# A change to a kernel

A Trainium2 kernel in raw Bass. Each change is traced through the code before it is run; then its result is given, and at the end why.

## The inputs

From the reference program:

~~~python
kernel_name = 'mk_early_fusion_d1_tok_img768_r4_62c36d'
~~~

The reference program's inputs, by name, type and shape:

~~~text
x: float32 [4, 32, 128, 128]
txt: float32 [4, 128, 192]
L0_tok_conv_w: float32 [128, 32, 8, 8]
L0_tok_conv_b: float32 [128]
L0_tok_ln1_g: float32 [2, 128]
L0_tok_ln1_b: float32 [2, 128]
L0_tok_qkv_w: float32 [2, 128, 1536]
L0_tok_out_w: float32 [2, 512, 128]
L0_tok_out_b: float32 [2, 128]
L0_tok_ln2_g: float32 [2, 128]
L0_tok_ln2_b: float32 [2, 128]
L0_tok_ff1_w: float32 [2, 128, 512]
L0_tok_ff1_b: float32 [2, 512]
L0_tok_ff2_w: float32 [2, 512, 128]
L0_tok_ff2_b: float32 [2, 128]
L0_tok_lnf_g: float32 [128]
L0_tok_lnf_b: float32 [128]
L0_tok_head_w: float32 [128, 192]
L0_tok_head_b: float32 [192]
L0_attn_g: float32 [512, 512]
L0_attn_attention_mask: float32 [1, 512]
L0_attn_Wq: float32 [192, 192]
L0_attn_bq: float32 [192]
L0_attn_Wv: float32 [192, 192]
L0_attn_bv: float32 [192]
L0_ffn_norm_scale: float32 [192]
L0_ffn_gate_w: float32 [16, 192]
L0_ffn_gate_b: float32 [16]
L0_ffn_mlp1_w: float32 [16, 768, 192]
L0_ffn_mlp1_b: float32 [16, 768]
L0_ffn_mlp2_w: float32 [16, 192, 384]
L0_ffn_mlp2_b: float32 [16, 192]
~~~

## The kernel

This version passes the check below. Parts that the changes do not touch are left out, as marked.

~~~python
import concourse.bass as bass
from concourse import mybir
from contextlib import ExitStack
import math
P = 128
NB, NPIX, D, KT = 4, 256, 128, 16
NT_IMG = NB * NPIX // P
LAYERS, INNER, HD, MLP = 2, 512, 64, 512
NPAIR = INNER // P
C, NH, DH = 192, 12, 16
NT = 12
KEYB = 12
QS = 1536
CB = C - P
QG = 4
QW = QS // QG
STK = 52
STKW = 68
ROW2 = 64
E, TOPK, FF = 16, 4, 384
BUCKET = QS + P
BIAS_BANK = (3, 4, 5, 0, 1, 2)
SPARE = E * BUCKET
MT = (TOPK * QS - E) // P + E
NSPARE = MT - TOPK * NT
COMB = C
TOKEN = C + E
RW = C + E + 1
DUMP = NT * P
LANE = [("conv", 0)]
# ... lines 31 to 33 left out
FIRST_LANE = LANE + [("S0", 0), ("S1", 0), ("S2", 0)]
TEXT_LANE = [("N", 0), ("PT", 0), ("PP", 0)]
def schedule():
    lanes = [(len(LANE) - 5 + i, TEXT_LANE, None, (6 * i + 2, 6 * i + 5)) for i in range(2)]
    lanes += [(b, LANE if b else FIRST_LANE, b, (3 * b, 3 * b + 1)) for b in range(NB)]
    return [(*lane[slot - start], b, tiles) for slot in range(len(LANE) + NB - 1)
            for start, lane, b, tiles in lanes if 0 <= slot - start < len(lane)]
NORMS = ("conv", "C", "D2", "H", "N")
ACC_JOBS = {"conv": 2, "A": 2, "K": 1, "C": 2, "D2": 2, "H": 2, "PP": 2}
ACT_JOBS = {"T": 1, "A": 2, "D1": 2, "PT": 1}
TOK_ACC = sum(ACC_JOBS.get(_s, 0) for _s, *_ in schedule())
def fusion_kernel(nc, patches, conv_w, cols, rows, qkv_w, out_w, ff1_w, ff2_w, head_w, txt,
                  wqv_a, wqv_b, gate_a, gate_b, nscale, w1_a, w1_b, w2, b2, out, xs):
    f32, f16, i32, u32 = mybir.dt.float32, mybir.dt.float16, mybir.dt.int32, mybir.dt.uint32
    ALU, ACT, AX = mybir.AluOpType, mybir.ActivationFunctionType, mybir.AxisListType
    ctx = ExitStack()
    with ctx:
        def sb(name, shape, dt=f32):
            return ctx.enter_context(nc.sbuf_tensor(name, shape, dt))
        def sem(name):
            return ctx.enter_context(nc.semaphore(name))
        ps = ctx.enter_context(nc.psum_tensor("ps", [P, 8 * 512], f32))
        def bank(i):
            return ps[:, i * 512:(i + 1) * 512]
        big = sb("big", [P, E * 2 * 768 + E * 3 * C])
        at = [0]
        def carve(n):
            at[0] += n
            return big[:, at[0] - n:at[0]]
# ... lines 63 to 78 left out
        mid = sb("mid", [P, 8448 + NH * STKW])
        probs = [mid[:, i * QS:(i + 1) * QS] for i in range(3)]
        ab = mid[:, 3 * QS:5 * QS].bitcast(f16)
        keysT, keysT2 = [[ab[p0:p0 + STK, (2 * i) * QS:(2 * i + 1) * QS] for i in range(2)] for p0 in (0, ROW2)]
        qrysT, qrysT2 = [[ab[p0:p0 + STK, (2 * i + 1) * QS:(2 * i + 2) * QS] for i in range(2)] for p0 in (0, ROW2)]
        vhead = [mid[:, 5 * QS + i * KEYB * 32:5 * QS + (i + 1) * KEYB * 32]
                 .rearrange("p (k d) -> p k d", k=KEYB) for i in range(2)]
        stk = mid[:, 5 * QS + 2 * KEYB * 32:5 * QS + 2 * KEYB * 32 + NH * STKW].bitcast(f16)
        key_tok = stk[:, 0:NH * STKW].rearrange("p (h c) -> p h c", h=NH)
        qry_tok = stk[:, NH * STKW:2 * NH * STKW].rearrange("p (h c) -> p h c", h=NH)
        x_res = mid[:, 0:1024].rearrange("p (t d) -> p t d", t=NT_IMG)
        x_nrm = mid[:, 1024:2048].rearrange("p (t d) -> p t d", t=NT_IMG)
        ctx_bd = mid[:, 2048:4096].rearrange("p (b k d) -> p b k d", b=NB, k=NPAIR)
        ctx_w = mid[:, 4096:6144].rearrange("p (b k d) -> p b k d", b=NB, k=NPAIR)
# ... lines 93 to 117 left out
        v_dram = nc.dram_tensor("v_dram", (QS, C), f32, kind="Internal").ap()
# ... lines 119 to 121 left out
        ident = sb("ident", [P, P])
        ident16 = sb("ident16", [P, P], f16)
        ones = sb("ones", [P, P])
        tri = sb("tri", [P, P])
        zero_rows = sb("zero_rows", [P, RW])
        gatea_sb = sb("gatea_sb", [P, E])
        gateb_sb = sb("gateb_sb", [CB + 1, E])
# ... lines 129 to 165 left out
        top_i = sb("top_i", [P, 8], u32)
        top_f = sb("top_f", [P, TOPK])
        onehot = sb("onehot", [P, TOPK, E])
        mask = sb("mask", [P, E])
        seen = sb("seen", [P, E])
        slot_e = sb("slot_e", [P, E])
        slot_oh = sb("slot_oh", [P, TOPK, E])
        comb_all = sb("comb_all", [P, NT, E])
# ... lines 174 to 184 left out
        consts_ready = sem("consts_ready")
# ... lines 186 to 198 left out
        scores_ready, probs_ready, probs_used = sem("scores_ready"), sem("probs_ready"), sem("probs_used")
        stack_ready, tr_ready, tr_taken = sem("stack_ready"), sem("tr_ready"), sem("tr_taken")
# ... lines 201 to 207 left out
        t_ready, mask_ready, slots_ready, rows_out = (sem("t_ready"), sem("mask_ready"), sem("slots_ready"),
                                                      sem("rows_out"))
# ... lines 210 to 222 left out
        combT_psum, combT_ready = sem("combT_psum"), sem("combT_ready")
        bias_psum, bias_added = sem("bias_psum"), sem("bias_added")
        out_init, plan_consts = sem("out_init"), sem("plan_consts")
        NCONST = 18
        TR7 = 7
        def tr_base(r):
            return r * TR7 + 6
        def held_wait(eng, s, value):
            if not isinstance(value, int):
                value = eng.snap(value)
                eng.wait_ge(consts_ready, NCONST)
            eng.wait_ge(s, value)
        class Chain:
            def __init__(self, eng, s):
                self.eng, self.sem, self.base, self.n = eng, s, 0, 0
            def __call__(self, ins, held=False):
                self.n += 1
                ins.then_inc(self.sem, 1)
                (held_wait if held else type(self.eng).wait_ge)(self.eng, self.sem, self.base + self.n)
            def rebase(self, base):
                self.base, self.n = base, 0
        DVE_STEPS = 22
        POOL_STEPS = 2
        SP_PADS, ACT_PADS = range(0, 10), range(10, E)
        def pad_bucket(eng, e):
            first = eng.value_load(pad0_i[0:1, e:e + 1], min_val=0, max_val=SPARE - 2 * P)
            eng.dma_start(xs[bass.ds(first, 2 * P), :].rearrange("(t p) c -> p t c", p=P),
                          zero_rows[:].unsqueeze(1).broadcast_to([P, 2, RW])).then_inc(pads_out, 16)
        block = ctx.enter_context(nc.Block())
        @block.sync
        def _(sp):
# ... lines 254 to 257 left out
            for dst, src, s in ((rows_sb, rows[:, 0:5 * D].broadcast_to([P, 5 * D]), rows_in), (cols_sb[:], cols, cols_in),
# ... lines 259 to 262 left out
                                (headb_sb, rows[:, 5 * D:5 * D + C].broadcast_to([P, C]), headb_in)):
                sp.dma_start(dst, src).then_inc(s, 16)
            for dst, src in ((wqva_sb, wqv_a), (wqvb_sb, wqv_b), (gatea_sb[:], gate_a), (gateb_sb[:], gate_b),
                             (nscale_sb[:], nscale.broadcast_to([P, C]))):
                sp.dma_start(dst, src).then_inc(small_in, 16)
            for b in range(NB):
                sp.dma_start(h_res[:, 3 * b + 2, :], txt[b]).then_inc(small_in, 16)
# ... lines 270 to 277 left out
            sp.wait_ge(v_out, 16 * NT)
            sp.dma_start(qv[:, :, C:2 * C], v_dram.rearrange("(t h) c -> t h c", h=NH)).then_inc(v_in, 16)
            sp.wait_ge(acc_taken, TOK_ACC)
            for e in range(0, E, 4):
# ... lines 282 to 290 left out
            def load_rows(j, r, free=True):
                if free:
                    sp.wait_ge(x_read, j - 1)
                    sp.wait_ge(x_copied, j - 1)
                row = sp.value_load(row_i[0:1, bass.ds(j, 1)], min_val=0, max_val=SPARE + (NSPARE - 1) * P)
                sp.dma_start(xt[r], xs[bass.ds(row, P), :]).then_inc(x_in[r], 16)
            load_rows(0, 0, False)
            load_rows(1, 1, False)
# ... lines 299 to 303 left out
        def _(pool):
            step = Chain(pool, pool_step)
            nc.gpsimd.memset(ident[:], 0.0).then_inc(consts_ready, 1)
            nc.gpsimd.memset(ident16[:], 0.0).then_inc(consts_ready, 1)
            nc.gpsimd.memset(ones[:], 1.0).then_inc(consts_ready, 1)
            pool.wait_ge(consts_ready, 3)
            nc.gpsimd.affine_select(out=ident[:], in_=ident[:], compare_op=ALU.not_equal, fill=1.0, base=0,
                                    pattern=[[-1, P]], channel_multiplier=1).then_inc(consts_ready, 1)
            nc.gpsimd.affine_select(out=ident16[:], in_=ident16[:], compare_op=ALU.not_equal, fill=1.0, base=0,
                                    pattern=[[-1, P]], channel_multiplier=1).then_inc(consts_ready, 1)
            nc.gpsimd.affine_select(out=tri[:], in_=ones[:], compare_op=ALU.is_gt, fill=0.0, base=0,
                                    pattern=[[1, P]], channel_multiplier=-1).then_inc(consts_ready, 1)
            nc.gpsimd.memset(zero_rows[:], 0.0).then_inc(consts_ready, 1)
            nc.gpsimd.memset(phalf[:], 0.5).then_inc(consts_ready, 1)
            nc.gpsimd.memset(nhalf[:], -0.5).then_inc(consts_ready, 1)
            nc.gpsimd.memset(mid[:, 2048:4096], 0.0).then_inc(consts_ready, 1)
            nc.gpsimd.memset(seen[:], 0.0).then_inc(consts_ready, 1)
            nc.gpsimd.memset(euler[:], math.e).then_inc(consts_ready, 1)
            for dst, pat, per_partition in ((iota_e, [[1, E]], 0), (bucket0, [[BUCKET, E]], 0), (token_no, [[P, NT]], 1)):
                nc.gpsimd.iota(dst[:], pattern=pat, base=0, channel_multiplier=per_partition,
                               allow_small_or_imprecise_dtypes=True).then_inc(consts_ready, 1)
            for i, dst in enumerate((hnT[0], hnT[1], tT)):
                pool.wait_ge(consts_ready, NCONST - 3 + i)
                nc.gpsimd.memset(dst[CB:CB + 1, P:2 * P], 1.0).then_inc(consts_ready, 1)
            pool.wait_ge(consts_ready, NCONST)
            step(nc.gpsimd.iota(zero_rows[:, TOKEN:RW].bitcast(u32), pattern=[[0, 1]], base=DUMP, channel_multiplier=1))
            pool.dma_start(xs[SPARE:SPARE + NSPARE * P, :].rearrange("(t p) c -> p t c", p=P),
# ... lines 331 to 334 left out
            def ln_rstd(i, n):
                pool.wait_ge(mv_ready, i + 1)
                step(nc.gpsimd.tensor_scalar(vps[:, 0:n], mv[:, 0:n, 1], 1e-5, None, ALU.add))
                nc.gpsimd.tensor_tensor(rstd[:, 0:n], vps[:, 0:n], nhalf[:, 0:n], ALU.pow).then_inc(rstd_ready, 1)
            def norm_root(n):
                pool.wait_ge(ss_ready, n + 1)
                nc.gpsimd.tensor_tensor(nrm[:], ss[:], phalf[:, 0:NH], ALU.pow).then_inc(nrm_ready, 1)
            norms, qs = 0, 0
            for stage, l, b, _ in schedule():
                if stage == "S0":
                    nc.gpsimd.memset(key_tok[:, :, 50:52], -0.5).then_inc(consts_ready, 1)
                    for part in (key_tok, qry_tok):
                        nc.gpsimd.memset(part[:, :, STK:STKW], 0.0).then_inc(consts_ready, 1)
                    nc.gpsimd.memset(qry_tok[:, :, 48:50], -0.5).then_inc(consts_ready, 1)
                    norm_root(0)
                if stage == "S1":
# ... lines 351 to 373 left out
            def head_v(n, r):
                nc.gpsimd.tensor_copy(vhead[r][:, :, 0:DH], qv[:, :, bass.ds(n * DH + C, DH)]).then_inc(vhead_ready, 1)
            def route(r, par):
                pool.wait_ge(onrm_ready, r + 1)
                hr = h_res[:, bass.ds(r, 1), :].rearrange("p a c -> p (a c)")
                nc.gpsimd.tensor_tensor(hr, hr, o_nrm[:], ALU.add).then_inc(h_ready, 1)
            def route2(r, par):
                hr = h_res[:, bass.ds(r, 1), :].rearrange("p a c -> p (a c)")
                held_wait(pool, lmv_ready, r + 1)
                step(nc.gpsimd.tensor_scalar(vps[:, 0:1], mv[:, 0, 1:2], 1e-5, None, ALU.add))
                nc.gpsimd.tensor_tensor(rstd[:, 0:1], vps[:, 0:1], nhalf[:, 0:1], ALU.pow).then_inc(lrstd_ready, 1)
                held_wait(pool, ms_ready, r + 1)
                step(nc.gpsimd.tensor_scalar(mse[:], ms[:], 1.0 / C, 1e-5, ALU.mult, ALU.add))
                nc.gpsimd.tensor_tensor(rms[:], mse[:], nhalf[:, 0:1], ALU.pow).then_inc(rms_ready, 1)
                nc.gpsimd.tensor_tensor(hr, hr, ln[:], ALU.add).then_inc(base_ready, 1)
            def scatter(r, par):
                held_wait(pool, gd_ready, r + 1)
                nc.gpsimd.tensor_tensor(wexp[:], euler[:], gd[:], ALU.pow).then_inc(wexp_ready, 1)
                if isinstance(r, int) and r == NT - 1:
                    pool.wait_ge(pads_out, 16 * E)
                held_wait(pool, slots_ready, r + 1)
                for k in range(TOPK):
                    nc.gpsimd.indirect_dma_start(
                        xs[:, :], bass.IndirectOffsetOnAxis(ap=slot_u[:, k:k + 1], axis=0),
                        t_row[:], None).then_inc(rows_out, 16)
# ... lines 399 to 430 left out
            def expert(j, r, added=None):
                if added is not None:
                    pool.wait_ge(y_out, added * 16)
                    pool.wait_ge(y_psum, added + 1)
                pool.wait_ge(sig_ready, j + 1)
                pool.wait_ge(prod_ready, j + 1)
                nc.gpsimd.tensor_tensor(actv[r], prod[r], sig[r], ALU.mult).then_inc(actv_ready, 1)
            def add_rows(j, r):
                held_wait(pool, y_ready2, j + 1)
                nc.gpsimd.indirect_dma_start(
                    out[:, :], bass.IndirectOffsetOnAxis(ap=tok_idx[r], axis=0), yt[r], None,
                    compute_op=ALU.add).then_inc(y_out, 16)
# ... lines 443 to 461 left out
        def _(pe):
            acc, acts, kts = [0], [0], [0]
            def acc_job():
                if acc[0] >= 2:
                    pe.wait_ge(acc_taken, acc[0] - 1)
                acc[0] += 1
                return bank((acc[0] - 1) % 2)
            def act_job():
                if acts[0] >= 2:
                    pe.wait_ge(act_taken, acts[0] - 1)
                acts[0] += 1
                return bank(2 + (acts[0] - 1) % 2)
            b7 = bank(7)
            b7h = bank(7).bitcast(f16)
            def stacks(g, n, job):
                if not isinstance(job, int) or job:
                    pe.wait_ge(tr_taken, job)
                if g == 0:
                    pe.wait_ge(stack_ready, n + 1)
                for s in range(8):
                    k = 8 * g + s
                    src = key_tok[:, k, :] if k < NH else qry_tok[:, k - NH, :]
                    last = nc.tensor.transpose(b7h[0:STKW, s * P:(s + 1) * P], src, ident16[:])
                last.then_inc(tr_ready, 1)
            pe.wait_ge(consts_ready, NCONST)
            trks, trqs, ctxws = 0, 0, 0
            norms, qs = 0, 0
            norm_of, t_job, kt_of, v_job, trk_of, trq_of, ctx_job, ctxw_of, hid_job, pt_of = ({} for _ in range(10))
            for stage, l, b, tiles in schedule():
# ... lines 491 to 632 left out
                if stage == "S2":
                    pe.wait_ge(trk_taken, trks)
                    pe.wait_ge(ctxw_taken, ctxws)
                    for g in range(3):
                        stacks(g, 0, g)
                if stage in NORMS:
                    norms += 1
                    norm_of[b] = norm_of[tiles] = norms
            SETS = [ps[:, 0:QS], ps[:, QS:2 * QS]]
            oacc = bank(6)
            def scores(n_par, kb, s):
                if s is not None:
                    pe.wait_ge(probs_ready, s)
                for c, keys, qrys, row in ((0, keysT, qrysT, 0), (1, keysT2, qrysT2, ROW2), (2, keysT, qrysT, 0)):
                    last = nc.tensor.matmul(SETS[kb % 2][:, c * 512:(c + 1) * 512], keys[n_par][:, kb * P:(kb + 1) * P],
                                            qrys[n_par][:, c * 512:(c + 1) * 512], start=True, stop=True,
                                            tile_position=(row, 0))
                last.then_inc(scores_ready, 1)
            def weighted(n, par, kb):
                if kb == 0:
                    pe.wait_ge(vhead_ready, n + 1)
                    pe.wait_ge(oacc_ready, n)
                pe.wait_ge(probs_ready, n * KEYB + (kb + 1))
                for g in range(QG):
                    last = nc.tensor.matmul(oacc[32 * g:32 * g + 32, 0:QW], vhead[par][:, kb, :],
                                            probs[kb % 3][:, g * QW:(g + 1) * QW], start=(kb == 0),
                                            stop=(kb == KEYB - 1), tile_position=(0, 32 * g))
                last.then_inc(probs_used, 1)
            def out_transpose(r, job):
                pe.wait_ge(tr_taken, job)
                pe.wait_ge(oacc_ready, r + 1)
                for c in range(3):
                    last = nc.tensor.transpose(b7[:, c * P:(c + 1) * P], o_acc[:, c * P:(c + 1) * P], ident[:])
                last.then_inc(tr_ready, 1)
            def t_transpose(r, par, job):
                pe.wait_ge(tr_taken, job)
                pe.wait_ge(t_ready, r + 1)
                nc.tensor.transpose(b7[:, 0:P], t_row[:, 0:P], ident[:])
                nc.tensor.transpose(b7[0:CB, P:2 * P], t_row[:, P:C], ident[:]).then_inc(tr_ready, 1)
            def logits(job):
                pe.wait_ge(tr_taken, job)
                nc.tensor.matmul(b7[:, 0:E], tT[:, 0:P], gatea_sb[:], start=True, stop=False)
                nc.tensor.matmul(b7[:, 0:E], tT[0:CB + 1, P:2 * P], gateb_sb[:], start=False, stop=True).then_inc(tr_ready, 1)
            def ranks(r, job):
                pe.wait_ge(tr_taken, job)
                pe.wait_ge(mask_ready, r + 1)
                nc.tensor.matmul(b7[:, 0:E], tri[:], mask[:], start=True, stop=False)
                nc.tensor.matmul(b7[:, 0:E], ones[:], seen[:], start=False, stop=True).then_inc(tr_ready, 1)
            def counts(tiles, job):
                pe.wait_ge(tr_taken, job)
                pe.wait_ge(slots_ready, tiles)
                nc.tensor.matmul(b7[:, 0:E], ones[:], seen[:], start=True, stop=True).then_inc(tr_ready, 1)
            def pe_head(n, r, par, first, last):
                base = 3 if first else tr_base(r)
                for kb in range(KEYB):
                    if kb + 2 < KEYB:
                        scores(par, kb + 2, n * KEYB + (kb + 1))
                    elif not last:
                        if kb + 2 == KEYB:
                            pe.wait_ge(tr_taken, base + (3 if first else 4))
                        scores(1 - par, kb + 2 - KEYB, n * KEYB + (kb + 1))
                    weighted(n, par, kb)
                    if first:
                        if kb in (5, 7, 9):
                            stacks((kb - 5) // 2, n + 1, base + (kb - 5) // 2)
                    elif not last:
                        if kb == 1: out_transpose(r, base)
                        if kb == 2: stacks(0, n + 1, base + 1)
                        if kb == 4: stacks(1, n + 1, base + 2)
                        if kb == 5: stacks(2, n + 1, base + 3)
                        if kb == 7: t_transpose(r, 1 - par, base + 4)
                        if kb == 8: logits(base + 5)
                        if kb == 10: ranks(r, base + 6)
                    else:
                        if kb == 1: out_transpose(r, base)
                        if kb == 4: t_transpose(r, 1 - par, base + 1)
                        if kb == 5: logits(base + 2)
                        if kb == 6: ranks(r, base + 3)
                        if kb == 7: counts(NT - 1, base + 4)
            pe.wait_ge(acc_taken, TOK_ACC)
            pe.wait_ge(tr_taken, 3)
            scores(0, 0, None)
            scores(0, 1, None)
            pe_head(0, None, 0, True, False)
# ... lines 717 to 727 left out
            def weighted_bias(pair):
                for s in range(2):
                    t = 2 * pair + s
                    last = nc.tensor.matmul(bank(BIAS_BANK[pair])[:, s * C:s * C + C], combT[:, t * P:(t + 1) * P], b2_sb,
                                            start=True, stop=True)
                last.then_inc(bias_psum, 1)
# ... lines 734 to 746 left out
            weighted_bias(5)
            pe.wait_ge(tr_taken, base + 5)
            pe.wait_ge(plan_cols_ready, 1)
            for c in range(2):
                last = nc.tensor.matmul(b7[0:1, c * P:(c + 1) * P], plan_cols[:, c:c + 1], ident[:], start=True, stop=True)
            last.then_inc(tr_ready, 1)
            pe.wait_ge(w_in, 16 * 12)
            pe.wait_ge(plan_ready, 1)
            pe.wait_ge(tr_taken, base + 6)
            pe.wait_ge(bias_added, NT // 2)
            def x_transpose(j, r, n_loaded):
                pe.wait_ge(x_in[r], n_loaded)
                o = bank(7 * r)
                nc.tensor.transpose(o[:, 0:P], xt[r][:, 0:P], ident[:])
                nc.tensor.transpose(o[0:CB, P:2 * P], xt[r][:, P:C], ident[:]).then_inc(x_read, 1)
            def mlp1(j, r, wait=True):
                ex = pe.value_load(ej_i[0:1, bass.ds(j, 1)], min_val=0, max_val=E - 1)
                pe.wait_ge(xT_ready, j + 1)
                if wait:
                    pe.wait_ge(lin_ready, j - 1)
                for half in range(2):
                    o = bank(1 + 2 * half + r)[:, 0:FF]
                    nc.tensor.matmul(o, xtT[r][:, 0:P], w1a_sb[:, bass.ds(ex * 768 + half * FF, FF)], start=True, stop=False)
                    nc.tensor.matmul(o, xtT[r][0:CB + 1, P:2 * P], w1b_sb[0:CB + 1, bass.ds(ex * 768 + half * FF, FF)],
                                     start=False, stop=True).then_inc(h_done, 1)
            def act_transpose(j, r, wait=True):
                pe.wait_ge(actv_ready, j + 1)
                if wait:
                    pe.wait_ge(aT_ready, j)
                for c in range(3):
                    last = nc.tensor.transpose(bank(5)[:, c * P:(c + 1) * P], actv[r][:, c * P:(c + 1) * P], ident[:])
                last.then_inc(aT_psum, 1)
            def mlp2(j, r, wait=True):
                ex = pe.value_load(ej_i[0:1, bass.ds(j, 1)], min_val=0, max_val=E - 1)
                pe.wait_ge(aT_ready, j + 1)
                if wait:
                    pe.wait_ge(y_sb, j)
                for c in range(3):
                    last = nc.tensor.matmul(bank(6)[:, 0:C], actT[r][:, c * P:(c + 1) * P],
                                            w2_sb[:, bass.ds((ex * 3 + c) * C, C)], start=(c == 0), stop=(c == 2))
                last.then_inc(y_psum, 1)
# ... lines 788 to 826 left out
        def _(act):
            acts = [0]
            def act_job():
                acts[0] += 1
                act.wait_ge(act_ready, acts[0])
                return bank(2 + (acts[0] - 1) % 2)
# ... lines 833 to 875 left out
            SETS = [ps[:, 0:QS], ps[:, QS:2 * QS]]
            def act_head(n):
                for kb in range(KEYB):
                    act.wait_ge(scores_ready, n * KEYB + (kb + 1))
                    if not isinstance(n, int) or n * KEYB + kb >= 3:
                        act.wait_ge(probs_used, n * KEYB + kb - 2)
                    nc.scalar.activation(probs[kb % 3], SETS[kb % 2], ACT.Exp, scale=0.5).then_inc(probs_ready, 1)
                    if kb == 0 and not (isinstance(n, int) and n == 0):
                        sums_copy(n)
            def sums_copy(n):
                act.wait_ge(probs_used, n * KEYB)
                nc.scalar.activation(o_acc[:], bank(6)[:, 0:QW], ACT.Identity).then_inc(oacc_ready, 1)
# ... lines 888 to 899 left out
            def x_copy(j, r):
                ex = act.value_load(ej_i[0:1, bass.ds(j, 1)], min_val=0, max_val=E - 1)
                act.wait_ge(x_read, j + 1)
                o = bank(7 * r)
                nc.scalar.activation(xtT[r][:, 0:P], o[:, 0:P], ACT.Identity)
                nc.scalar.activation(xtT[r][0:CB, P:2 * P], o[0:CB, P:2 * P], ACT.Identity).then_inc(xT_ready, 1)
                nc.scalar.activation(w_all[:, bass.ds(j, 1)], xt[r][:, bass.ds(ex + COMB, 1)], ACT.Identity)
                nc.scalar.activation(tok_all[:, bass.ds(j, 1)], xt[r][:, TOKEN:RW].bitcast(u32),
                                     ACT.Identity).then_inc(x_copied, 1)
            def sigmoid(j, r):
                act.wait_ge(glu_ready, j + 1)
                nc.scalar.activation(sig[r], glu[r], ACT.Sigmoid, scale=1.702).then_inc(sig_ready, 1)
            def y_tile(j, r, wait=True):
                act.wait_ge(y_psum, j + 1)
                if wait:
                    act.wait_ge(y_out, j * 16 - 16)
                act.wait_ge(x_copied, j + 1)
                nc.scalar.activation(yt[r], bank(6)[:, 0:C], ACT.Identity, scale=w_all[:, bass.ds(j, 1)]).then_inc(y_sb, 1)
                nc.scalar.activation(tok_idx[r], tok_all[:, bass.ds(j, 1)], ACT.Identity).then_inc(y_ready2, 1)
# ... lines 919 to 949 left out
        def _(dve):
            step = Chain(dve, dve_step)
            acc, lns = [0], [0]
            def acc_job():
                acc[0] += 1
                dve.wait_ge(acc_ready, acc[0])
                return bank((acc[0] - 1) % 2)
# ... lines 957 to 969 left out
            def image_norm(b):
                layer_norm([x_res[:, 2 * b + s, :] for s in range(2)], [x_nrm[:, 2 * b + s, :] for s in range(2)])
            b7 = bank(7)
            b7h = bank(7).bitcast(f16)
            def heads(ap):
                return ap.rearrange("p (h d) -> p h d", h=NH)
            def per_head(ap):
                return ap.unsqueeze(2).broadcast_to([P, NH, DH])
            def prep_squares(n):
                qh = qv[:, bass.ds(n, 1), 0:C].rearrange("p a c -> p (a c)")
                step(nc.vector.tensor_tensor(sq[:], qh, qh, ALU.mult))
                nc.vector.reduce_sum(ss[:], heads(sq[:]), AX.X).then_inc(ss_ready, 1)
            def prep(n):
                qh = qv[:, bass.ds(n, 1), 0:C].rearrange("p a c -> p (a c)")
                dve.wait_ge(nrm_ready, n + 1)
                step(nc.vector.tensor_scalar(nrmc[:], nrm[:], 1e-12, None, ALU.max))
                step(nc.vector.reciprocal(rn[:], nrmc[:]))
                step(nc.vector.tensor_tensor(heads(qn[:]), heads(qh), per_head(rn[:]), ALU.mult))
                nc.vector.tensor_copy(key_tok[:, :, 0:16], heads(qn[:]))
                step(nc.vector.tensor_tensor(sq[:], qn[:], qn[:], ALU.mult))
                nc.vector.tensor_tensor(key_tok[:, :, 32:48], heads(qn[:]), key_tok[:, :, 0:16], ALU.subtract)
                step(nc.vector.reduce_sum(aa[:], heads(sq[:]), AX.X))
                nc.vector.tensor_copy(key_tok[:, :, 16:32], key_tok[:, :, 0:16])
                step(nc.vector.tensor_copy(key_tok[:, :, 48:49], aa[:].unsqueeze(2)))
                nc.vector.tensor_copy(qry_tok[:, :, 0:16], key_tok[:, :, 0:16])
                nc.vector.tensor_copy(qry_tok[:, :, 32:48], key_tok[:, :, 0:16])
                nc.vector.tensor_copy(qry_tok[:, :, 16:32], key_tok[:, :, 32:48])
                step(nc.vector.tensor_tensor(key_tok[:, :, 49:50], aa[:].unsqueeze(2), key_tok[:, :, 48:49], ALU.subtract))
                nc.vector.tensor_copy(qry_tok[:, :, 50:52], key_tok[:, :, 48:50]).then_inc(stack_ready, 1)
            def stack_copy(g, par, job):
                dve.wait_ge(tr_ready, job + 1)
                src = b7h[0:STK, :].rearrange("p (s n) -> p s n", s=8)
                def heads_of(t, order):
                    return t[par].rearrange(order, h=NH)
                lo, hi = 8 * g, 8 * g + 8
                nk = max(0, min(hi, NH) - lo)
                copies = []
                if nk:
                    copies += [(heads_of(t, "p (h t) -> p h t")[:, lo:lo + nk, :], src[:, 0:nk, :]) for t in (keysT, keysT2)]
                if nk < 8:
                    copies += [(heads_of(qrysT, "p (h t) -> p h t")[:, lo + nk - NH:hi - NH, :], src[:, nk:8, :])]
                if g == 2:
                    copies += [(heads_of(qrysT2, "p (h t) -> p h t")[:, 4:8, :], src[:, 0:4, :])]
                for dst, part in copies:
                    last = nc.vector.tensor_copy(dst, part)
                last.then_inc(tr_taken, 1)
            dve.wait_ge(rows_in, 16)
            kts, qs, trqs, ctxws, biases, acts, pt_job = 0, 0, 0, 0, 0, 0, 0
            kt_of, bias_of = {}, {}
            for stage, l, b, tiles in schedule():
# ... lines 1020 to 1097 left out
                if stage == "S1":
                    dve.wait_ge(consts_ready, NCONST + 4)
                    prep(0)
                    prep_squares(1)
                if stage == "S2":
                    for g in range(3):
                        stack_copy(g, 0, g)
            prep(1)
            assert acc[0] == TOK_ACC, acc[0]
            dve.wait_ge(acc_taken, acc[0])
            def output(r, job):
                dve.wait_ge(tr_ready, job + 1)
                src = b7[:, 0:QW].rearrange("p (c g d) -> p c g d", c=3, g=QG)
                step(nc.vector.reciprocal(o_rec[:].unsqueeze(3), src[:, :, :, 16:17]))
                dst = o_nrm[:].rearrange("p (g c d) -> p c g d", g=QG, c=3)
                nc.vector.tensor_tensor(dst, src[:, :, :, 0:DH], o_rec[:].unsqueeze(3).broadcast_to([P, 3, QG, DH]),
                                        ALU.mult).then_inc(onrm_ready, 1)
                nc.vector.tensor_copy(bank_mark[:], ones[:, 0:1]).then_inc(tr_taken, 1)
            def norm_stats(r, par):
                hr = h_res[:, bass.ds(r, 1), :].rearrange("p a c -> p (a c)")
                dve.wait_ge(h_ready, r + 1)
                step(nc.vector.bn_stats(stat[:, 0, :], hr))
                nc.vector.memset(bank_mark[:], 0.0)
                nc.vector.bn_aggr(mv[:, 0, :], stat[:, 0, :]).then_inc(lmv_ready, 1)
            def norm_square(r, par):
                hr = h_res[:, bass.ds(r, 1), :].rearrange("p a c -> p (a c)")
                dve.wait_ge(lrstd_ready, r + 1)
                dve.wait_ge(lmv_ready, r + 1)
                step(nc.vector.tensor_scalar(ln[:], hr, mv[:, 0, 0:1], rstd[:, 0:1], ALU.subtract, ALU.mult))
                step(nc.vector.tensor_tensor(sq[:], ln[:], ln[:], ALU.mult))
                nc.vector.reduce_sum(ms[:], sq[:], AX.X).then_inc(ms_ready, 1)
            def norm_rows(r, par):
                dve.wait_ge(rms_ready, r + 1)
                dve.wait_ge(rows_out, r * (16 * TOPK) + 32)
                nc.vector.scalar_tensor_tensor(t_row[:, 0:C], ln[:], rms[:], nscale_sb[:], ALU.mult,
                                               ALU.mult).then_inc(t_ready, 1)
                nc.vector.tensor_copy(t_row[:, TOKEN:RW].bitcast(u32), token_no[:, bass.ds(r, 1)])
            def tT_copy(job):
                dve.wait_ge(tr_ready, job + 1)
                nc.vector.tensor_copy(tT[:, 0:P], b7[:, 0:P])
                nc.vector.tensor_copy(tT[0:CB, P:2 * P], b7[0:CB, P:2 * P]).then_inc(tr_taken, 1)
            def choose(r, job):
                dve.wait_ge(tr_ready, job + 1)
                nc.vector.tensor_copy(logit[:], b7[:, 0:E]).then_inc(tr_taken, 1)
                held_wait(dve, tr_taken, job + 1)
                step(nc.vector.max(top8[:], logit[:]))
                nc.vector.tensor_scalar(gd[:], top8[:, 0:TOPK], top8[:, 0:1], None, ALU.subtract).then_inc(gd_ready, 1)
                step(nc.vector.max_index(top_i[:], top8[:], logit[:]))
                step(nc.vector.tensor_copy(top_f[:], top_i[:, 0:TOPK]))
                step(nc.vector.tensor_tensor(onehot[:], iota_e[:].unsqueeze(1).broadcast_to([P, TOPK, E]),
                                             top_f[:].unsqueeze(2).broadcast_to([P, TOPK, E]), ALU.is_equal))
                nc.vector.reduce_sum(mask[:], onehot[:].rearrange("p k e -> p e k"), AX.X).then_inc(mask_ready, 1)
            def place(r, par, job):
                dve.wait_ge(tr_ready, job + 1)
                nc.vector.tensor_tensor(slot_e[:], b7[:, 0:E], bucket0[:], ALU.add).then_inc(tr_taken, 1)
                dve.wait_ge(tr_taken, job + 1)
                step(nc.vector.tensor_tensor(slot_oh[:], onehot[:], slot_e[:].unsqueeze(1).broadcast_to([P, TOPK, E]), ALU.mult))
                step(nc.vector.tensor_tensor(seen[:], seen[:], mask[:], ALU.add))
                step(nc.vector.reduce_sum(slot_f[:], slot_oh[:], AX.X))
                nc.vector.tensor_copy(slot_u[:], slot_f[:]).then_inc(slots_ready, 1)
            def weigh(r):
                comb = comb_all[:, bass.ds(r, 1), :].rearrange("p a e -> p (a e)")
                dve.wait_ge(wexp_ready, r + 1)
                nc.vector.tensor_tensor(slot_oh[:], onehot[:], wexp[:].unsqueeze(2).broadcast_to([P, TOPK, E]), ALU.mult)
                step(nc.vector.reduce_sum(wsum[:], wexp[:], AX.X))
                nc.vector.reduce_sum(slot_e[:], slot_oh[:].rearrange("p k e -> p e k"), AX.X)
                step(nc.vector.reciprocal(wrec[:], wsum[:]))
                nc.vector.tensor_scalar(t_row[:, COMB:TOKEN], slot_e[:], wrec[:], None, ALU.mult)
                step(nc.vector.tensor_scalar(comb, slot_e[:], wrec[:], None, ALU.mult))
            def dve_head(n, r, par, first, last, prep2=True):
                base = 3 if first else tr_base(r)
                if not first:
                    output(r, base)
                if first:
                    for g in range(3):
                        stack_copy(g, 1 - par, base + g)
                elif not last:
                    stack_copy(0, 1 - par, base + 1)
                    norm_stats(r, 1 - par)
                    stack_copy(1, 1 - par, base + 2)
                    norm_square(r, 1 - par)
                    stack_copy(2, 1 - par, base + 3)
                    norm_rows(r, 1 - par)
                    if prep2:
                        prep_squares(n + 2)
                    tT_copy(base + 4)
                    choose(r, base + 5)
                    weigh(r)
                    place(r, 1 - par, base + 6)
                else:
                    norm_stats(r, 1 - par)
                    norm_square(r, 1 - par)
                    norm_rows(r, 1 - par)
                    tT_copy(base + 1)
                    choose(r, base + 2)
                    weigh(r)
                    place(r, 1 - par, base + 3)
                    dve.wait_ge(slots_ready, NT - 1)
                    dve.wait_ge(tr_ready, base + 5)
                    nc.vector.tensor_tensor(slot_e[:], b7[:, 0:E], bucket0[:], ALU.add).then_inc(tr_taken, 1)
                    dve.wait_ge(tr_taken, base + 5)
                    nc.vector.tensor_copy(pad0_i, slot_e[0:1, :]).then_inc(cnt_ready, 1)
                if first:
                    prep_squares(n + 2)
                if not last and prep2:
                    prep(n + 2)
# ... lines 1204 to 1253 left out
            def clip(j, r):
                dve.wait_ge(h_done, j * 2 + 1)
                if not isinstance(j, int) or j >= 2:
                    dve.wait_ge(actv_ready, j - 1)
                nc.vector.tensor_scalar(glu[r], bank(1 + r)[:, 0:FF], 7.0, None, ALU.min).then_inc(glu_ready, 1)
                dve.wait_ge(h_done, j * 2 + 2)
                nc.vector.tensor_scalar(lin[r], bank(3 + r)[:, 0:FF], -7.0, 7.0, ALU.max, ALU.min).then_inc(lin_ready, 1)
                dve.wait_ge(lin_ready, j + 1)
                nc.vector.scalar_tensor_tensor(prod[r], lin[r], 1.0, glu[r], ALU.add, ALU.mult).then_inc(prod_ready, 1)
            def actT_copy(j, r):
                dve.wait_ge(aT_psum, j + 1)
                nc.vector.tensor_copy(actT[r], bank(5)[:, 0:FF]).then_inc(aT_ready, 1)
# ... lines 1266 to 1280 left out
def kernel(**inputs):
# ... lines 1282 to 1287 left out
    def fold(w, k):
        return cc(np.moveaxis(w.reshape((k, 128) + w.shape[1:]), 0, 1))
# ... lines 1290 to 1319 left out
    args = [nc.dram_tensor(n, v.shape, mybir.dt.from_np(v.dtype), kind="ExternalInput").ap() for n, v in arrays.items()]
    f32 = mybir.dt.float32
    out = nc.dram_tensor("out", (DUMP + P, C), f32, kind="ExternalOutput").ap()
    xs = nc.dram_tensor("expert_in", (SPARE + NSPARE * P, RW), f32, kind="Internal").ap()
# ... lines 1324 to 1327 left out
~~~

## The check

Each version is built for the chip and then run in the instruction-level simulator with its race detector on. The run must end, and the outputs must be finite and agree with the reference within bounds. A version can fail by a data race, a semaphore race, a deadlock, NaN or inf, wrong values, a read of memory that it has not written, or a refusal by the build. The simulator fills memory that was never written with NaN and refuses most reads of bytes that still belong to an earlier tile.

## Change 1, to the kernel above

~~~diff
--- before.py
+++ after.py
@@ -15,7 +15,7 @@
 QG = 4
 QW = QS // QG
 STK = 52
-STKW = 68
+STKW = 64
 ROW2 = 64
 E, TOPK, FF = 16, 4, 384
 BUCKET = QS + P
@@ -79,13 +79,13 @@
         mid = sb("mid", [P, 8448 + NH * STKW])
         probs = [mid[:, i * QS:(i + 1) * QS] for i in range(3)]
         ab = mid[:, 3 * QS:5 * QS].bitcast(f16)
-        keysT, keysT2 = [[ab[p0:p0 + STK, (2 * i) * QS:(2 * i + 1) * QS] for i in range(2)] for p0 in (0, ROW2)]
-        qrysT, qrysT2 = [[ab[p0:p0 + STK, (2 * i + 1) * QS:(2 * i + 2) * QS] for i in range(2)] for p0 in (0, ROW2)]
+        keysT, qrysT = [[ab[:, (2 * i + k) * QS:(2 * i + k + 1) * QS] for i in range(2)] for k in range(2)]
         vhead = [mid[:, 5 * QS + i * KEYB * 32:5 * QS + (i + 1) * KEYB * 32]
                  .rearrange("p (k d) -> p k d", k=KEYB) for i in range(2)]
         stk = mid[:, 5 * QS + 2 * KEYB * 32:5 * QS + 2 * KEYB * 32 + NH * STKW].bitcast(f16)
         key_tok = stk[:, 0:NH * STKW].rearrange("p (h c) -> p h c", h=NH)
         qry_tok = stk[:, NH * STKW:2 * NH * STKW].rearrange("p (h c) -> p h c", h=NH)
+        stack_pair = [t.rearrange("p (j i) c -> p j (i c)", i=2) for t in (key_tok, qry_tok)]
         x_res = mid[:, 0:1024].rearrange("p (t d) -> p t d", t=NT_IMG)
         x_nrm = mid[:, 1024:2048].rearrange("p (t d) -> p t d", t=NT_IMG)
         ctx_bd = mid[:, 2048:4096].rearrange("p (b k d) -> p b k d", b=NB, k=NPAIR)
@@ -122,7 +122,8 @@
         ident = sb("ident", [P, P])
         ident16 = sb("ident16", [P, P], f16)
         ones = sb("ones", [P, P])
-        tri = sb("tri", [P, P])
+        tri = sb("tri", [P, P], f16)
+        ones16 = sb("ones16", [P, P], f16)
         zero_rows = sb("zero_rows", [P, RW])
         gatea_sb = sb("gatea_sb", [P, E])
         gateb_sb = sb("gateb_sb", [CB + 1, E])
@@ -166,8 +167,8 @@
         top_i = sb("top_i", [P, 8], u32)
         top_f = sb("top_f", [P, TOPK])
         onehot = sb("onehot", [P, TOPK, E])
-        mask = sb("mask", [P, E])
-        seen = sb("seen", [P, E])
+        mask = sb("mask", [P, E], f16)
+        seen = sb("seen", [P, E], f16)
         slot_e = sb("slot_e", [P, E])
         slot_oh = sb("slot_oh", [P, TOPK, E])
         comb_all = sb("comb_all", [P, NT, E])
@@ -223,10 +224,10 @@
         combT_psum, combT_ready = sem("combT_psum"), sem("combT_ready")
         bias_psum, bias_added = sem("bias_psum"), sem("bias_added")
         out_init, plan_consts = sem("out_init"), sem("plan_consts")
-        NCONST = 18
-        TR7 = 7
+        NCONST = 19
+        TR7 = 6
         def tr_base(r):
-            return r * TR7 + 6
+            return r * TR7 + 4
         def held_wait(eng, s, value):
             if not isinstance(value, int):
                 value = eng.snap(value)
@@ -306,12 +307,13 @@
             nc.gpsimd.memset(ident[:], 0.0).then_inc(consts_ready, 1)
             nc.gpsimd.memset(ident16[:], 0.0).then_inc(consts_ready, 1)
             nc.gpsimd.memset(ones[:], 1.0).then_inc(consts_ready, 1)
-            pool.wait_ge(consts_ready, 3)
+            nc.gpsimd.memset(ones16[:], 1.0).then_inc(consts_ready, 1)
+            pool.wait_ge(consts_ready, 4)
             nc.gpsimd.affine_select(out=ident[:], in_=ident[:], compare_op=ALU.not_equal, fill=1.0, base=0,
                                     pattern=[[-1, P]], channel_multiplier=1).then_inc(consts_ready, 1)
             nc.gpsimd.affine_select(out=ident16[:], in_=ident16[:], compare_op=ALU.not_equal, fill=1.0, base=0,
                                     pattern=[[-1, P]], channel_multiplier=1).then_inc(consts_ready, 1)
-            nc.gpsimd.affine_select(out=tri[:], in_=ones[:], compare_op=ALU.is_gt, fill=0.0, base=0,
+            nc.gpsimd.affine_select(out=tri[:], in_=ones16[:], compare_op=ALU.is_gt, fill=0.0, base=0,
                                     pattern=[[1, P]], channel_multiplier=-1).then_inc(consts_ready, 1)
             nc.gpsimd.memset(zero_rows[:], 0.0).then_inc(consts_ready, 1)
             nc.gpsimd.memset(phalf[:], 0.5).then_inc(consts_ready, 1)
@@ -478,10 +480,8 @@
                     pe.wait_ge(tr_taken, job)
                 if g == 0:
                     pe.wait_ge(stack_ready, n + 1)
-                for s in range(8):
-                    k = 8 * g + s
-                    src = key_tok[:, k, :] if k < NH else qry_tok[:, k - NH, :]
-                    last = nc.tensor.transpose(b7h[0:STKW, s * P:(s + 1) * P], src, ident16[:])
+                for s in range(6):
+                    last = nc.tensor.transpose(b7h[:, s * P:(s + 1) * P], stack_pair[g][:, s, :], ident16[:])
                 last.then_inc(tr_ready, 1)
             pe.wait_ge(consts_ready, NCONST)
             trks, trqs, ctxws = 0, 0, 0
@@ -633,7 +633,7 @@
                 if stage == "S2":
                     pe.wait_ge(trk_taken, trks)
                     pe.wait_ge(ctxw_taken, ctxws)
-                    for g in range(3):
+                    for g in range(2):
                         stacks(g, 0, g)
                 if stage in NORMS:
                     norms += 1
@@ -643,9 +643,10 @@
             def scores(n_par, kb, s):
                 if s is not None:
                     pe.wait_ge(probs_ready, s)
-                for c, keys, qrys, row in ((0, keysT, qrysT, 0), (1, keysT2, qrysT2, ROW2), (2, keysT, qrysT, 0)):
-                    last = nc.tensor.matmul(SETS[kb % 2][:, c * 512:(c + 1) * 512], keys[n_par][:, kb * P:(kb + 1) * P],
-                                            qrys[n_par][:, c * 512:(c + 1) * 512], start=True, stop=True,
+                for c, row, q0 in ((0, 0, 0), (2, ROW2, 256), (1, 0, 512)):
+                    last = nc.tensor.matmul(SETS[kb % 2][:, c * 512:(c + 1) * 512],
+                                            keysT[n_par][row:row + STK, kb * P:(kb + 1) * P],
+                                            qrysT[n_par][row:row + STK, q0:q0 + 512], start=True, stop=True,
                                             tile_position=(row, 0))
                 last.then_inc(scores_ready, 1)
             def weighted(n, par, kb):
@@ -677,32 +678,31 @@
                 pe.wait_ge(tr_taken, job)
                 pe.wait_ge(mask_ready, r + 1)
                 nc.tensor.matmul(b7[:, 0:E], tri[:], mask[:], start=True, stop=False)
-                nc.tensor.matmul(b7[:, 0:E], ones[:], seen[:], start=False, stop=True).then_inc(tr_ready, 1)
+                nc.tensor.matmul(b7[:, 0:E], ones16[:], seen[:], start=False, stop=True).then_inc(tr_ready, 1)
             def counts(tiles, job):
                 pe.wait_ge(tr_taken, job)
                 pe.wait_ge(slots_ready, tiles)
-                nc.tensor.matmul(b7[:, 0:E], ones[:], seen[:], start=True, stop=True).then_inc(tr_ready, 1)
+                nc.tensor.matmul(b7[:, 0:E], ones16[:], seen[:], start=True, stop=True).then_inc(tr_ready, 1)
             def pe_head(n, r, par, first, last):
-                base = 3 if first else tr_base(r)
+                base = 2 if first else tr_base(r)
                 for kb in range(KEYB):
                     if kb + 2 < KEYB:
                         scores(par, kb + 2, n * KEYB + (kb + 1))
                     elif not last:
                         if kb + 2 == KEYB:
-                            pe.wait_ge(tr_taken, base + (3 if first else 4))
+                            pe.wait_ge(tr_taken, base + (2 if first else 3))
                         scores(1 - par, kb + 2 - KEYB, n * KEYB + (kb + 1))
                     weighted(n, par, kb)
                     if first:
-                        if kb in (5, 7, 9):
-                            stacks((kb - 5) // 2, n + 1, base + (kb - 5) // 2)
+                        if kb == 5: stacks(0, n + 1, base)
+                        if kb == 8: stacks(1, n + 1, base + 1)
                     elif not last:
                         if kb == 1: out_transpose(r, base)
                         if kb == 2: stacks(0, n + 1, base + 1)
                         if kb == 4: stacks(1, n + 1, base + 2)
-                        if kb == 5: stacks(2, n + 1, base + 3)
-                        if kb == 7: t_transpose(r, 1 - par, base + 4)
-                        if kb == 8: logits(base + 5)
-                        if kb == 10: ranks(r, base + 6)
+                        if kb == 7: t_transpose(r, 1 - par, base + 3)
+                        if kb == 8: logits(base + 4)
+                        if kb == 10: ranks(r, base + 5)
                     else:
                         if kb == 1: out_transpose(r, base)
                         if kb == 4: t_transpose(r, 1 - par, base + 1)
@@ -710,7 +710,7 @@
                         if kb == 6: ranks(r, base + 3)
                         if kb == 7: counts(NT - 1, base + 4)
             pe.wait_ge(acc_taken, TOK_ACC)
-            pe.wait_ge(tr_taken, 3)
+            pe.wait_ge(tr_taken, 2)
             scores(0, 0, None)
             scores(0, 1, None)
             pe_head(0, None, 0, True, False)
@@ -975,6 +975,10 @@
                 return ap.rearrange("p (h d) -> p h d", h=NH)
             def per_head(ap):
                 return ap.unsqueeze(2).broadcast_to([P, NH, DH])
+            def pairs(ap):
+                return ap.rearrange("p (j i) c -> p i j c", i=2)
+            def halves(ap):
+                return ap.rearrange("p (i j) c -> p i j c", i=2)
             def prep_squares(n):
                 qh = qv[:, bass.ds(n, 1), 0:C].rearrange("p a c -> p (a c)")
                 step(nc.vector.tensor_tensor(sq[:], qh, qh, ALU.mult))
@@ -991,27 +995,22 @@
                 step(nc.vector.reduce_sum(aa[:], heads(sq[:]), AX.X))
                 nc.vector.tensor_copy(key_tok[:, :, 16:32], key_tok[:, :, 0:16])
                 step(nc.vector.tensor_copy(key_tok[:, :, 48:49], aa[:].unsqueeze(2)))
-                nc.vector.tensor_copy(qry_tok[:, :, 0:16], key_tok[:, :, 0:16])
-                nc.vector.tensor_copy(qry_tok[:, :, 32:48], key_tok[:, :, 0:16])
-                nc.vector.tensor_copy(qry_tok[:, :, 16:32], key_tok[:, :, 32:48])
+                nc.vector.tensor_copy(pairs(qry_tok[:, :, 0:16]), halves(key_tok[:, :, 0:16]))
+                nc.vector.tensor_copy(pairs(qry_tok[:, :, 32:48]), halves(key_tok[:, :, 0:16]))
+                nc.vector.tensor_copy(pairs(qry_tok[:, :, 16:32]), halves(key_tok[:, :, 32:48]))
                 step(nc.vector.tensor_tensor(key_tok[:, :, 49:50], aa[:].unsqueeze(2), key_tok[:, :, 48:49], ALU.subtract))
-                nc.vector.tensor_copy(qry_tok[:, :, 50:52], key_tok[:, :, 48:50]).then_inc(stack_ready, 1)
+                nc.vector.tensor_copy(pairs(qry_tok[:, :, 50:52]), halves(key_tok[:, :, 48:50])).then_inc(stack_ready, 1)
             def stack_copy(g, par, job):
                 dve.wait_ge(tr_ready, job + 1)
-                src = b7h[0:STK, :].rearrange("p (s n) -> p s n", s=8)
-                def heads_of(t, order):
-                    return t[par].rearrange(order, h=NH)
-                lo, hi = 8 * g, 8 * g + 8
-                nk = max(0, min(hi, NH) - lo)
-                copies = []
-                if nk:
-                    copies += [(heads_of(t, "p (h t) -> p h t")[:, lo:lo + nk, :], src[:, 0:nk, :]) for t in (keysT, keysT2)]
-                if nk < 8:
-                    copies += [(heads_of(qrysT, "p (h t) -> p h t")[:, lo + nk - NH:hi - NH, :], src[:, nk:8, :])]
-                if g == 2:
-                    copies += [(heads_of(qrysT2, "p (h t) -> p h t")[:, 4:8, :], src[:, 0:4, :])]
-                for dst, part in copies:
-                    last = nc.vector.tensor_copy(dst, part)
+                if g == 0:
+                    for i in range(2):
+                        src = b7h[ROW2 * i:ROW2 * i + STK, 0:6 * P].rearrange("p (j n) -> p j n", j=6)
+                        for row in (0, ROW2):
+                            dst = keysT[par][row:row + STK, :].rearrange("p (j i n) -> p i j n", j=6, i=2)[:, i]
+                            last = nc.vector.tensor_copy(dst, src)
+                else:
+                    nc.vector.tensor_copy(qrysT[par][:, 0:6 * P], b7h[:, 0:6 * P])
+                    last = nc.vector.tensor_copy(qrysT[par][0:STK, 6 * P:8 * P], b7h[ROW2:ROW2 + STK, 0:2 * P])
                 last.then_inc(tr_taken, 1)
             dve.wait_ge(rows_in, 16)
             kts, qs, trqs, ctxws, biases, acts, pt_job = 0, 0, 0, 0, 0, 0, 0
@@ -1100,7 +1099,7 @@
                     prep(0)
                     prep_squares(1)
                 if stage == "S2":
-                    for g in range(3):
+                    for g in range(2):
                         stack_copy(g, 0, g)
             prep(1)
             assert acc[0] == TOK_ACC, acc[0]
@@ -1146,7 +1145,8 @@
                 step(nc.vector.tensor_copy(top_f[:], top_i[:, 0:TOPK]))
                 step(nc.vector.tensor_tensor(onehot[:], iota_e[:].unsqueeze(1).broadcast_to([P, TOPK, E]),
                                              top_f[:].unsqueeze(2).broadcast_to([P, TOPK, E]), ALU.is_equal))
-                nc.vector.reduce_sum(mask[:], onehot[:].rearrange("p k e -> p e k"), AX.X).then_inc(mask_ready, 1)
+                with nc.allow_low_precision(reason="a sum of zeros and ones"):
+                    nc.vector.reduce_sum(mask[:], onehot[:].rearrange("p k e -> p e k"), AX.X).then_inc(mask_ready, 1)
             def place(r, par, job):
                 dve.wait_ge(tr_ready, job + 1)
                 nc.vector.tensor_tensor(slot_e[:], b7[:, 0:E], bucket0[:], ALU.add).then_inc(tr_taken, 1)
@@ -1165,25 +1165,24 @@
                 nc.vector.tensor_scalar(t_row[:, COMB:TOKEN], slot_e[:], wrec[:], None, ALU.mult)
                 step(nc.vector.tensor_scalar(comb, slot_e[:], wrec[:], None, ALU.mult))
             def dve_head(n, r, par, first, last, prep2=True):
-                base = 3 if first else tr_base(r)
+                base = 2 if first else tr_base(r)
                 if not first:
                     output(r, base)
                 if first:
-                    for g in range(3):
+                    for g in range(2):
                         stack_copy(g, 1 - par, base + g)
                 elif not last:
                     stack_copy(0, 1 - par, base + 1)
                     norm_stats(r, 1 - par)
                     stack_copy(1, 1 - par, base + 2)
                     norm_square(r, 1 - par)
-                    stack_copy(2, 1 - par, base + 3)
                     norm_rows(r, 1 - par)
                     if prep2:
                         prep_squares(n + 2)
-                    tT_copy(base + 4)
-                    choose(r, base + 5)
+                    tT_copy(base + 3)
+                    choose(r, base + 4)
                     weigh(r)
-                    place(r, 1 - par, base + 6)
+                    place(r, 1 - par, base + 5)
                 else:
                     norm_stats(r, 1 - par)
                     norm_square(r, 1 - par)
~~~

### Trace

**Step 1. The hunks.**
1. `STKW` 68 → 64: `mid` shrinks, and `stk` rows are 64 f16 per head.
2. `keysT`, `qrysT` span 128 partitions; `keysT2`, `qrysT2` go; `stack_pair` is new.
3. `tri` becomes f16; new f16 `ones16`.
4. `mask`, `seen` become f16.
5. `NCONST` 19, `TR7` 6, `tr_base` offset 4.
6. Pool: memset of `ones16`, wait at 4, `tri` made from `ones16`.
7. `stacks`: six 128×128 transposes into bank 7; S2 runs two jobs.
8. `scores`: new (bank, row, query offset) triples.
9. `ranks`, `counts` use `ones16`; `pe_head` jobs renumbered.
10. `prep` writes `qry_tok` through `pairs`/`halves`; `stack_copy` rewritten.
11. `mask` sum under `allow_low_precision`; `dve_head` jobs renumbered.

**Step 2. `consts_ready`.** Increments: 4 memsets, 3 selects, 5 more memsets before `euler` (`zero_rows`, `phalf`, `nhalf`, `mid`, `seen`), `euler`, 3 iotas: 4+3+5+1+3 = 16 = `NCONST - 3`. The three waited memsets give 19. S0 still adds four (one, a loop of two, one), with `STK:STKW` = 52:64 non-empty, so `NCONST + 4` = 23 is met. PE reads `ones16` after `pe.wait_ge(consts_ready, NCONST)`.

**Step 3. Job numbers on bank 7.** S2: jobs 0, 1, then `pe.wait_ge(tr_taken, 2)`. First head: jobs 2, 3; the wait `base + 2` = 4 at kb = 10 covers both copies. r = 0: base 4; `output` 4, stacks 5 and 6, `tT_copy` 7, `choose` 8, `place` 9. The wait `base + 3` = 7 means jobs up to 6 are taken. r = 1 starts at 10 = 4+6. For r = 10 the base is 64, and the last branch keeps offsets 0 to 4 on both engines. The lines that call the heads and set `base` after them are left out. PE and DVE agree in every printed place.

Is `keysT[1 - par]` overwritten while old scores read it? For the head n, the scores of head n−1 on that parity precede the transposes of `stacks` in PE's matmul order, which the Trainium skill (TensorE: Matmul & The Clock Gate) states is also completion order. `dve.wait_ge(tr_ready, job + 1)` closes it.

**Step 4. Layout.** `stack_pair[g][:, s, :]` holds positions 2s and 2s+1, 64 columns each. After the transpose, position 2s+i is on partitions 64i to 64i+63. Six outputs take 768 f16 = 1536 bytes of the 2 KiB bank.

Keys: `(j i n)` places slot s, half i at column (2s+i)·128, which is head 2s+i. Both row groups get all 12 heads.

Queries: `pairs` element (i, j) is position 2j+i, and `halves` element (i, j) is head 6i+j. So partitions 0:52 hold heads 0–5 in columns 0:768, and partitions 64:116 hold heads 6–11. The second copy adds heads 6, 7 to rows 0:52, columns 768:1024.
- c = 0: row 0, columns 0:512, heads 0–3.
- c = 2: row 64, columns 256:768, slots 2–5, heads 8–11.
- c = 1: row 0, columns 512:1024, heads 4–7.

The column order of `SETS` is unchanged. All columns read were written. Columns 48:50 and 52:64 are the same constants for each head, so the permutation leaves them right. The row tiles 0 and 64 write different banks.

**Step 5. Same-engine neighbours in `prep`.** The first three `pairs` copies read `key_tok[:, :, 0:16]` and `32:48`, whose writers are followed by `step` instructions before the read, as earlier; the fourth reads `48:50`, written by `step` instructions. In `stack_copy(1)` the two copies write disjoint columns and both only read bank 7. No new read-after-write appears.

**Step 6. Do the wider `qrysT` bytes collide with an earlier tenant?** `qrysT[par][:, 0:6 * P]` now writes partitions 52–63 and 116–127, untouched before. In f32 columns of `mid`, `qrysT[0]` starts at 4608+768 = 5376, inside `ctx_w` (4096:6144). Rows 0:52 of the same columns were written at S2 before the change too, and `ctx_w` readers cover all partitions, so the order that held then covers these rows. One difference: before, g = 0 wrote key heads 0–7 (4608:5120), also inside `ctx_w`, so the first write is no earlier now. The S0 memsets move with the smaller `stk`, which stays within 8448 to the end of `mid`. Other carves of `mid` are in left-out lines.

**Step 7. A removed wait.** `stack_copy(2)` carried `dve.wait_ge(tr_ready, base + 4)` between `norm_square` and `norm_rows`. That ordered DVE after PE's third `stacks`. What depended on it? `prep(n + 2)` overwrites `key_tok`/`qry_tok`, which PE's stacks read; it comes after `place`, which waits on a later `tr_ready`. In the first head `prep` follows `stack_copy(1)`, whose wait covers both jobs. `norm_rows` writes `t_row`, last read by `t_transpose(r − 1)`, already awaited in `tT_copy`, and by the scatter, covered by `rows_out`. `norm_rows` reads `ln` after its `step`. `prep_squares` writes `sq` after the `reduce_sum(ms, sq)`; `rms_ready` depends on `ms_ready`, which closes that one.

On PE, `stacks(2)` carried `tr_taken ≥ base + 3`; `t_transpose` now waits for the same value, meaning job base+2 is copied out.

**Step 8. f16 values.** `seen` counts per partition at most 12 tiles; `mask` is 0 or 1. Both are exact, and sums up to 1536 form in fp32 PSUM. Each matmul has f16 on both operands: `tri`×`mask`, `ones16`×`seen`. `ones` remains for `bank_mark`. Whether left-out lines use `tri`, `mask` or `seen` with an f32 partner cannot be settled from the printed code.

**Step 9. Does a low-precision check catch another line?** The `reduce_sum` into f16 `mask` has its guard. `tensor_tensor(seen[:], seen[:], mask[:], ALU.add)` writes f16 without one; it is elementwise, not a reduction, and the passing `tensor_tensor(key_tok[:, :, 32:48], …, ALU.subtract)` also writes f16. That precedent is a subtraction and not in place, so it narrows the doubt without removing it. The Trainium skill does not say what the check covers.

**Step 10. Cross-partition copies.** New: PSUM source at partition 64 into SBUF at partition 0 over 52 partitions. Each has one tensor input, so the two-input quadrant rule of the Trainium skill (VectorE: DVE Perf Modes) does not apply. Starts are 0 and 64. The transposes write aligned pairs with even runs. The 4-D patterns have three free dims.

**Step 11. Weighing.** No fault follows from the printed lines: counts, job numbers and head order agree. Remaining doubts, in order of when met: a build refusal on the f16 `seen` add or an unseen mixed-dtype use; a mismatch of job numbers in left-out callers. The riskiest new access is the c = 2 matmul on `qrysT[n_par][64:116, 256:768]`, written by `tensor_copy(qrysT[par][:, 0:6 * P], b7h[:, 0:6 * P])` and ordered by `pe.wait_ge(tr_taken, base + (2 if first else 3))`, whose increment sits on the following copy. A pass is forecast.

Verdict before the run: it passes the check (chance of passing: 77 in 100).

### Result

The version passed the check.

## Why change 1 passed

A near version failed with a data race:

~~~text
PsumBankConflict: PSUM bank conflict (core 0): PE WRITE(ps) and the earlier PE WRITE(ps) both use PSUM bank 1, partitions 0-31, and nothing orders them: the earlier instruction is PE instruction #692 and engine PE is only synchronized with PE instructions through #690. PSUM collision: two Tensor Engine matmuls from different row tiles (stationary operands at SBUF partitions 64 and 0, tiling mode 64x128) write the same PSUM bank quadrant (partitions 0-127 and 0-127) without ordering. The PE array runs different row tiles of one tiling mode concurrently; on trn2 this is NRT error 1004 (PSUM_COLLISION) at 4 or more fp32 columns per matmul and silently wrong sums at 1-2 columns.
[cut]
~~~

From that version to this one (the hunks that bear on the fault; 14 others are left out):

~~~diff
--- before.py
+++ after.py
@@ -80,6 +80,5 @@
         probs = [mid[:, i * QS:(i + 1) * QS] for i in range(3)]
         ab = mid[:, 3 * QS:5 * QS].bitcast(f16)
-        keysT = [ab[:, (2 * i) * QS:(2 * i + 1) * QS] for i in range(2)]
-        qrysT = [ab[:, (2 * i + 1) * QS:(2 * i + 1) * QS + QS // 2] for i in range(2)]
+        keysT, qrysT = [[ab[:, (2 * i + k) * QS:(2 * i + k + 1) * QS] for i in range(2)] for k in range(2)]
         vhead = [mid[:, 5 * QS + i * KEYB * 32:5 * QS + (i + 1) * KEYB * 32]
                  .rearrange("p (k d) -> p k d", k=KEYB) for i in range(2)]
@@ -644,8 +644,8 @@
                 if s is not None:
                     pe.wait_ge(probs_ready, s)
-                for row, q0, n, p0 in ((0, 0, 512, 0), (ROW2, 0, 256, 768), (ROW2, 256, 512, 1024), (0, 512, 256, 512)):
-                    last = nc.tensor.matmul(SETS[kb % 2][:, p0:p0 + n],
+                for c, row, q0 in ((0, 0, 0), (2, ROW2, 256), (1, 0, 512)):
+                    last = nc.tensor.matmul(SETS[kb % 2][:, c * 512:(c + 1) * 512],
                                             keysT[n_par][row:row + STK, kb * P:(kb + 1) * P],
-                                            qrysT[n_par][row:row + STK, q0:q0 + n], start=True, stop=True,
+                                            qrysT[n_par][row:row + STK, q0:q0 + 512], start=True, stop=True,
                                             tile_position=(row, 0))
                 last.then_inc(scores_ready, 1)
@@ -1004,9 +1003,13 @@
             def stack_copy(g, par, job):
                 dve.wait_ge(tr_ready, job + 1)
-                if g < 2:
-                    for row in (0, ROW2):
-                        last = nc.vector.tensor_copy(keysT[par][row:row + STK, g * 6 * P:(g + 1) * 6 * P], b7h[0:STK, 0:6 * P])
+                if g == 0:
+                    for i in range(2):
+                        src = b7h[ROW2 * i:ROW2 * i + STK, 0:6 * P].rearrange("p (j n) -> p j n", j=6)
+                        for row in (0, ROW2):
+                            dst = keysT[par][row:row + STK, :].rearrange("p (j i n) -> p i j n", j=6, i=2)[:, i]
+                            last = nc.vector.tensor_copy(dst, src)
                 else:
-                    last = nc.vector.tensor_copy(qrysT[par], b7h[:, 0:6 * P])
+                    nc.vector.tensor_copy(qrysT[par][:, 0:6 * P], b7h[:, 0:6 * P])
+                    last = nc.vector.tensor_copy(qrysT[par][0:STK, 6 * P:8 * P], b7h[ROW2:ROW2 + STK, 0:2 * P])
                 last.then_inc(tr_taken, 1)
             dve.wait_ge(rows_in, 16)
~~~

The easiest place to break is `scores`, where consecutive matmuls run from row tiles 0 and `ROW2` = 64. The deciding rule is in the Trainium skill (PSUM — Partial Sum Buffer) and the message repeats it: two TensorE writes from different row tiles of one tiling mode into one bank × quadrant collide unless something orders them.

The near version split the 1536 columns by head halves. `(ROW2, 0, 256, 768)` wrote columns 768:1024 of `SETS[0]` from row 64, and `(0, 512, 256, 512)` wrote 512:768 from row 0. Both lie in bank 1, with no wait between them. They match the pair in the message: bank 1, stationary operands at partitions 64 and 0. The row-64 write is the second matmul of the call and the row-0 write the fourth, with the write to bank 2 between them.

This version issues `(0, 0, 0), (2, ROW2, 256), (1, 0, 512)`, each writing `c * 512:(c + 1) * 512`. Row 64 writes banks 2 and 5; row 0 writes banks 0, 1, 3 and 4. The line that permits this is `tensor_copy(qrysT[par][0:STK, 6 * P:8 * P], b7h[ROW2:ROW2 + STK, 0:2 * P])`. It puts heads 6 and 7 on rows 0:52, so heads 4–7 come from one row tile. The passing kernel kept whole banks the same way, through `qrysT2`. A run on a chip: not run.

The trace in hindsight. The forecast was right. Step 4 decided it: heads 6, 7 copied to rows 0:52 and "The row tiles 0 and 64 write different banks", though in one line and without the rule.

Step 2 says "5 more memsets before `euler`" and lists five, `zero_rows` to `seen`; the sum 16 holds.

Steps 3, 6 and 8 rested on left-out lines (head callers, other carves of `mid`, other users of `tri`, `mask`, `seen`). Step 9 left the unguarded f16 `seen` add open. The pass settles all four for the build and the simulator. Step 11 ranked the c = 2 read as riskiest; the near version shows the bank split was the live risk.

To carry over. When a change redistributes matmuls over row tiles (`tile_position` rows 0 and 64), map each output's columns to its 512-column PSUM bank and check that no bank × quadrant gets unordered writes from two row tiles of one tiling mode.
